# A change to a kernel

A Trainium2 kernel in raw Bass. Each change is traced through the code before it is run; then its result is given, and at the end why.

## The inputs

From the reference program:

~~~python
kernel_name = 'mk_conv_seq_d2_conv_nhwc256_r4_bc0e19'
~~~

The reference program's inputs, by name, type and shape:

~~~text
x: float32 [16, 56, 56, 64]
L0_conv_gamma: float32 [64]
L0_conv_beta: float32 [64]
L1_conv_n1_g: float32 [64]
L1_conv_n1_b: float32 [64]
L1_conv_n2_g: float32 [64]
L1_conv_n2_b: float32 [64]
L1_conv_w1: float32 [2, 8, 8, 8]
L1_conv_b1: float32 [2, 8, 8]
L1_conv_w2: float32 [2, 8, 8, 8]
L1_conv_b2: float32 [2, 8, 8]
L1_conv_mw1: float32 [64, 256]
L1_conv_mb1: float32 [256]
L1_conv_mw2: float32 [256, 64]
L1_conv_mb2: float32 [64]
~~~

## The kernel

This version passes the check below. Parts that the changes do not touch are left out, as marked.

~~~python
from contextlib import ExitStack
import numpy as np
import concourse.bass as bass
from concourse import mybir
F32 = mybir.dt.float32
F32R = mybir.dt.float32r
I32 = mybir.dt.int32
ALU = mybir.AluOpType
ACT = mybir.ActivationFunctionType
AX_X = mybir.AxisListType.X
B, H, W, C = 16, 56, 56, 64
N_TOK = B * H * W
NB = 8
BS = C // NB
HID = 4 * C
KF = H // 2 + 1
PAIRS = B // 2
ROWS = 2 * H
FREE = W * C
WP = W // 2
CH = C // 2
KR = 2 * KF
KHP = (KF + 1) // 2
SPEC = KF * KF
EPS_COV, EPS_LN, LAM = 1e-3, 1e-5, 0.01
HH = HID // 2
RSQRT_GUESS = 1597463007.0
SLICES = 7
SW = W // SLICES
S1, S2, L1, L2, INVW, TR, B_CHUNKS = 0, 8, 16, 24, 32, 40, 56
A_CHUNKS, C_CHUNKS = 14, 42
RING_A, RING_B, RING_C = 2, 4, 2
C_ACT, C_DVE = 28, 14
def first(i):
    return isinstance(i, int) and i == 0
def tr_at(k):
    return TR + k if k < 4 else TR + 4 + 2 * (k - 4)
def fin_at(k):
    return TR + 5 + 2 * k if k < 4 else TR + 8 + k
L1_DVE = (5, 7)
B_READERS = [("act",)] * B_CHUNKS
for _k in range(8):
    B_READERS[L2 + _k] = ("dve",)
    B_READERS[tr_at(_k)] = ("act", "dve")
    B_READERS[fin_at(_k)] = ("dve",)
for _k in L1_DVE:
    B_READERS[L1 + _k] = ("dve",)
def b_done(who, k):
    return sum(who in readers for readers in B_READERS[:k + 1])
B_ACT, B_DVE = (b_done(who, B_CHUNKS - 1) for who in ("act", "dve"))
X_BESIDE = {1: [[0], [], [1], []], 2: [[2], [], [3], []], 3: [[4], [5], [6], []]}
def lo_done(s):
    return 1 if s == 0 else 2 * s
def out_done(s):
    return C_DVE if s == SLICES - 1 else 2 * s + 3
def c_reader(k):
    if k == 0:
        return "dve", lo_done(0)
    s, j = (k - 1) // 6, (k - 1) % 6
    if j < 4:
        return "act", 4 * s + j + 1
    if j == 4 and s < SLICES - 1:
        return "dve", lo_done(s + 1)
    return "dve", out_done(s)
CONST_COLS = {"f1": 2 * KR, "f2": 4 * KF, "invw": 2 * 224, "invh": ROWS, "mask1": 128, "mask2": 128,
              "below": C, "minus": C, "ident": 128, "pilot": 128}
PARAM_COLS = {"w1": 256, "w2": 256, "mw1": HID, "mw2": 2 * 128, "beta": C, "g1": C, "b1": C, "mb2": C,
              "fb2": 256, "gamma": 1, "g2": 1, "b2": 1, "fb1": 2, "mb1": 2}
def offsets(cols):
    at, out = 0, {}
    for name, n in cols.items():
        out[name] = (at, at + n)
        at += n
    return out, at
def build(nc, x, consts, params, out):
# ... lines 76 to 79 left out
    with ExitStack() as ctx:
        def sb(name, shape, dtype=F32):
            return ctx.enter_context(nc.sbuf_tensor(name, shape, dtype))
        def sem(name):
            return ctx.enter_context(nc.semaphore(name))
        cst = sb("cst", [128, c_n])
        prm = sb("prm", [128, p_n])
        def cc(name, rows=128):
            return cst[0:rows, c_at[name][0]:c_at[name][1]]
        def pp(name, rows=128):
            return prm[0:rows, p_at[name][0]:p_at[name][1]]
# ... lines 91 to 99 left out
        CW = 130
# ... lines 101 to 104 left out
        fbuf = sb("fbuf", [ROWS, FREE])
        n2 = sb("n2", [ROWS, FREE])
# ... lines 107 to 117 left out
        stats = sb("stats", [ROWS, W, 6])
        small = sb("small", [ROWS, 10, W])
        psum = ctx.enter_context(nc.psum_tensor("psum", [128, 8, 512], F32))
# ... lines 121 to 141 left out
        DV_WEIGHTS = 7
        DV_MEAN = DV_WEIGHTS + 11
        DV_COV = DV_MEAN + 1
        DV_DIAG = DV_COV + 4 * (C - 1) - 1 + 3
        DV_W = DV_DIAG + 1 + 3 * 3 + 2
        DV_WY = DV_W + 2
        DV_ALL = DV_WY + 1
        PE_MEAN, PE_HB = 3, 4
# ... lines 150 to 156 left out
        ln_step = [sem("ln1_step"), sem("ln2_step")]
# ... lines 158 to 161 left out
        n2_ready, f_biased, hi_ready = sem("n2_ready"), sem("f_biased"), sem("hi_ready")
# ... lines 163 to 174 left out
        def bc(ap2, n):
            return ap2.unsqueeze(2).broadcast_to((ROWS, n, C))
        def row(name, n):
            return pp(name, ROWS).unsqueeze(1).broadcast_to((ROWS, n, C))
        def layer_1_parts(k):
            part, half, b = k // 4, k // 2 % 2, k % 2
            a, z = L1_PARTS[part]
            t = ring_b[k % RING_B][:, 0:(z - a) * KF]
            return [(o_v[C * b:C * b + C, half, s, a:z, :], t[C * s:C * s + C, :].rearrange("p (k w) -> p k w", w=KF),
                     pp("fb1")[C * s:C * s + C, half:half + 1]) for s in range(2)]
        def turn_copy(copy, v, k):
            w0, n = TURN_WP[k]
            t = ring_b[tr_at(k) % RING_B][64 * v:64 * v + KR, 0:n * 128].rearrange("p (w b c) -> p b w c", b=2, c=C)
            g = o_g[:].rearrange("p (w v c) -> p w v c", v=2, c=C)
            for b in range(2):
                last = copy(g[C * b:C * b + KR, w0:w0 + n, v, :], t[:, b])
            return last
        with nc.Block() as block:
            @block.sync
            def _(sp):
                def load_for_covariance():
                    sp.dma_start(xin[:], x_v[0]).then_inc(s_x0, 16)
                    sp.dma_start(cst[:], consts).then_inc(s_cst, 16)
                    sp.dma_start(ybuf[:], x_v[1]).then_inc(s_x1, 16)
                    sp.dma_start(prm[:], params).then_inc(s_prm, 16)
                    with sp.Fori(1, PAIRS // 2) as i:
                        for j in range(2):
                            sp.wait_ge(s_cent, 2 * i - 1 + j)
                            sp.dma_start(xbuf[j][:], x_v[bass.ds(2 * i + j, 1)].rearrange("o p f -> (o p) f")).then_inc(s_x[j], 16)
                def load(p):
                    src = x_v[p] if isinstance(p, int) else x_v[bass.ds(p, 1)].rearrange("o p f -> (o p) f")
                    sp.dma_start(xin[:], src).then_inc(x_in, 16)
                def store(p, s):
                    sp.wait_ge(c_dve, p * C_DVE + out_done(s))
                    o = out_v[p] if isinstance(p, int) else out_v[bass.ds(p, 1)].rearrange("o p f -> (o p) f")
                    sp.dma_start(o[:, s * SW * C:(s + 1) * SW * C], oslice[:, s % 2, :]).then_inc(stored[s % 2], 16)
                load_for_covariance()
                sp.wait_ge(s_cent, PAIRS - 1)
                load(0)
                sp.wait_ge(pe_a, 7)
                load(1)
                sp.wait_ge(pe_a, A_CHUNKS + 7)
                load(2)
                with sp.Fori(1, PAIRS - 2) as i:
                    sp.wait_ge(pe_a, (i + 1) * A_CHUNKS + 7)
                    load(i + 2)
                    for s in range(SLICES):
                        store(i - 1, s)
                for p in range(PAIRS - 3, PAIRS):
                    for s in range(SLICES):
                        store(p, s)
                sp.wait_ge(stored[0], 16 * 4 * PAIRS)
                sp.wait_ge(stored[1], 16 * 3 * PAIRS)
            @block.gpsimd
            def _(pool):
                for t in cent:
                    nc.gpsimd.memset(t[:].rearrange("p (w k) -> p w k", k=CW)[:, :, 2 * C:CW], 1.0).then_inc(s_ones, 1)
                nc.gpsimd.memset(neg_lam[:], -LAM).then_inc(s_ones, 1)
                nc.gpsimd.memset(wy[:], 0.0).then_inc(s_ones, 1)
                nc.gpsimd.memset(o_g[:], 0.0).then_inc(s_ones, 1)
                nc.gpsimd.memset(u_r[:], 0.0).then_inc(s_ones, 1)
                h3, y3, r3, f3 = (t.rearrange("p (w c) -> p w c", c=C) for t in (h_nat, ybuf[:], r_nat, fbuf[:]))
                def bias_h(i):
                    for k in range(1 if first(i) else 2):
                        h = h3[:, k * WP:(k + 1) * WP]
                        pool.wait_ge(n1_ready, i * 2 + k + (1 if first(i) else 0))
                        nc.gpsimd.tensor_tensor(h, h, row("b1", WP), ALU.add).then_inc(h_ready, 1)
                def residual(i):
                    if not isinstance(i, int) or i > 0:
                        pool.wait_ge(b_dve, i * B_DVE)
                    pool.wait_ge(h_ready, i * 2 + 1)
                    nc.gpsimd.tensor_tensor(r3, h3, y3, ALU.add).then_inc(r_ready, 1)
                def bias_f(i):
                    pool.wait_ge(n2_ready, 2 * i + 2)
                    nc.gpsimd.tensor_tensor(f3, f3, row("mb2", W), ALU.add).then_inc(f_biased, 1)
                def shrunk_sum(i):
                    for c in range(8):
                        half, k = c // 4, c % 4
                        n = L2_KP[k] * 128
                        pool.wait_ge(shrunk, i * 8 + c + 1)
                        yk = y_v[0:2 * KR, 4 * k:4 * k + L2_KP[k], :].rearrange("p k (m h j) -> p h k m j", h=2, j=CH)[:, half]
                        a, b = (m[:, c % L2_BUFS, 0:n].rearrange("p (k m j) -> p k m j", m=4, j=CH) for m in (over, under))
                        nc.gpsimd.tensor_tensor(yk, a, b, ALU.subtract).then_inc(y_ready, 1)
                pool.wait_ge(s_prm, 16)
                bias_h(0)
                pool.wait_ge(h0_half, 1)
                residual(0)
                shrunk_sum(0)
                bias_h(1)
                with pool.Fori(1, PAIRS - 1) as i:
                    residual(i)
                    bias_f(i - 1)
                    shrunk_sum(i)
                    bias_h(i + 1)
                residual(PAIRS - 1)
                bias_f(PAIRS - 2)
                shrunk_sum(PAIRS - 1)
                bias_f(PAIRS - 1)
            @block.vector
            def _(dve):
                def rsqrt_newton(r, v, t, link):
                    link(nc.vector.tensor_scalar(r.bitcast(I32), v.bitcast(I32), -0.5, RSQRT_GUESS, ALU.mult, ALU.add))
                    for _ in range(3):
                        link(nc.vector.tensor_tensor(t, r, r, ALU.mult))
                        link(nc.vector.scalar_tensor_tensor(t, v, -0.5, t, ALU.mult, ALU.mult))
                        link(nc.vector.scalar_tensor_tensor(r, t, 1.5, r, ALU.add, ALU.mult))
                def covariance_and_factor():
                    count = [0]
                    def link(ins, wait=True):
                        ins.then_inc(s_dve, 1)
                        count[0] += 1
                        if wait:
                            dve.wait_ge(s_dve, count[0])
# ... lines 288 to 291 left out
                    def centre(j, x_count, cent_count):
                        dve.wait_ge(s_x[j], x_count)
                        if cent_count is not None:
                            dve.wait_ge(s_gram, cent_count)
                        nc.vector.tensor_tensor(
                            cent[j][:].rearrange("p (w k) -> p w k", k=CW)[:, :, 0:2 * C].rearrange("p w (t c) -> p w t c", t=2),
                            xbuf[j][:].rearrange("p (w t c) -> p w t c", t=2, c=C),
                            pilot[0:ROWS, :].unsqueeze(1).unsqueeze(1).broadcast_to((ROWS, WP, 2, C)),
                            ALU.subtract).then_inc(s_cent, 1)
# ... lines 301 to 336 left out
                    for k in range(C - 1):
# ... lines 338 to 348 left out
                        link(nc.vector.scalar_tensor_tensor(
                            elim[:, (k + 1) % 2, k + 1:k + 1 + C], row_k[:, 1:C + 1], mult[:, k % 2:k % 2 + 1],
                            now[:, k + 1:k + 1 + C], ALU.mult, ALU.add), wait=False)
                    dve.wait_ge(s_dve, count[0])
                    for j in range(2):
# ... lines 354 to 357 left out
                    link(nc.vector.tensor_tensor(scol[:, 3:4], scol[:, 2:3], pp("gamma", C), ALU.mult))
                    link(nc.vector.tensor_scalar(ediag[:], elim[:, (C - 1) % 2, C:2 * C], scol[:, 3:4], None, ALU.mult))
                    assert count[0] == DV_W
                    dve.wait_ge(s_pe, PE_HB + C - 1 + 1)
                    dve.wait_ge(s_ones, MEMSETS)
                    link(nc.vector.tensor_copy(wy[0:C, 0:C], wt_ps))
                    link(nc.vector.tensor_copy(wy[C:2 * C, C:2 * C], wt_ps))
                    assert count[0] == DV_WY
                    dve.wait_ge(s_pe, PE_HB)
                    link(nc.vector.tensor_tensor(hbias[:], hb_ps, pp("mb1"), ALU.add))
                    assert count[0] == DV_ALL
                LN_LINKS = 17
                def stat_w(src, ws):
                    for w in ws:
                        last = nc.vector.bn_stats(stats[:, w, :], src[:, w * C:(w + 1) * C])
                    return last
                def mean_rstd(i, ln):
                    count = [1]
                    def link(ins):
                        ins.then_inc(ln_step[ln], 1)
                        count[0] += 1
                        return count[0]
                    def need(n):
                        dve.wait_ge(ln_step[ln], i * LN_LINKS + n)
                    need(1)
                    me, ve, mo, vo = (stats[:, :, j] for j in (1, 2, 4, 5))
                    mean, dev, var, rstd, t = (small[:, 5 * ln + j, :] for j in range(5))
                    a = link(nc.vector.tensor_tensor(dev, me, mo, ALU.subtract))
                    link(nc.vector.scalar_tensor_tensor(var, ve, C * EPS_LN, vo, ALU.add, ALU.add))
                    b = link(nc.vector.tensor_tensor(mean, me, mo, ALU.add))
                    need(a)
                    a = link(nc.vector.scalar_tensor_tensor(dev, dev, 0.25, dev, ALU.mult, ALU.mult))
                    need(b)
                    link(nc.vector.tensor_scalar(mean, mean, 0.5, None, ALU.mult))
                    need(a)
                    need(link(nc.vector.scalar_tensor_tensor(var, var, 1.0 / C, dev, ALU.mult, ALU.add)))
                    rsqrt_newton(rstd, var, t, lambda ins: need(link(ins)))
                    assert count[0] == LN_LINKS
                def norm_count(i, ln, n):
                    return i * (4 if ln == 0 else 2) + n
                def half_w(t, k):
                    return t[:, k * WP * C:(k + 1) * WP * C].rearrange("p (w c) -> p w c", c=C)
                def subtract_mean(src, dst, ln, k):
                    nc.vector.tensor_tensor(half_w(dst, k), half_w(src, k), bc(small[:, 5 * ln, k * WP:(k + 1) * WP], WP),
                                            ALU.subtract).then_inc(norm_step[ln], 1)
                def multiply_rstd(dst, i, ln, k):
                    dve.wait_ge(norm_step[ln], norm_count(i, ln, 2 * k + 1 if ln == 0 else k + 1))
                    return nc.vector.tensor_tensor(half_w(dst, k), half_w(dst, k),
                                                   bc(small[:, 5 * ln + 3, k * WP:(k + 1) * WP], WP), ALU.mult)
                def ln1_stats(i, parts):
                    dve.wait_ge(a_dve, (i + 1) * 7)
                    for q in parts:
                        last = stat_w(ybuf, range(7 * q, 7 * q + 7))
                        if q == 7:
                            last.then_inc(ln_step[0], 1)
                def ln1_subtract(i, k):
                    subtract_mean(ybuf, h_nat, 0, k)
                def ln1_rstd(i, k):
                    multiply_rstd(h_nat, i, 0, k).then_inc(norm_step[0], 1)
                def ln1_gain(i, k):
                    dve.wait_ge(norm_step[0], norm_count(i, 0, 2 * k + 2))
                    return nc.vector.tensor_tensor(half_w(h_nat, k), half_w(h_nat, k), row("g1", WP), ALU.mult)
                def ln1_last(i, k):
                    ln1_gain(i, k).then_inc(n1_ready, 1)
                def ln2(i):
                    mean_rstd(i, 1)
                    for k in range(2):
                        subtract_mean(fbuf, n2, 1, k)
                        multiply_rstd(n2, i, 1, k).then_inc(n2_ready, 1)
                def ev_whiten(i, ks):
                    if not isinstance(i, int) or i > 0:
                        dve.wait_ge(r_ready, i)
                    for k in ks:
                        dve.wait_ge(pe_a, i * A_CHUNKS + 7 + k + 1)
                        nc.vector.tensor_tensor(
                            ybuf[:, k * 512:(k + 1) * 512].rearrange("p (w c) -> p w c", c=C),
                            ring_a[(k + 7) % RING_A][0:ROWS, :].rearrange("p (w c) -> p w c", c=C),
                            row("beta", 8), ALU.add).then_inc(a_dve, 1)
                def ev_layer_1(i):
                    for k in L1_DVE:
                        dve.wait_ge(pe_b, i * B_CHUNKS + L1 + k + 1)
                        for dst, src, bias in layer_1_parts(k):
                            last = nc.vector.tensor_scalar(dst, src, bias, 0.0, ALU.add, ALU.max)
                        last.then_inc(b_dve, 1)
                def ev_layer_2(i, half, ks):
                    for k in ks:
                        c = 4 * half + k
                        dve.wait_ge(pe_b, i * B_CHUNKS + L2 + c + 1)
                        if c >= L2_BUFS or not isinstance(i, int) or i > 0:
                            dve.wait_ge(shrunk, i * 8 + c - L2_BUFS + 1)
                        n = L2_KP[k] * 128
                        nc.vector.tensor_tensor(
                            layer2[:, c % L2_BUFS, 0:n].rearrange("p (k m) -> p k m", m=128),
                            ring_b[c % RING_B][0:2 * KR, 0:n].rearrange("p (k m) -> p k m", m=128),
                            pp("fb2", 2 * KR)[:, 128 * half:128 * half + 128].unsqueeze(1).broadcast_to((2 * KR, n // 128, 128)),
                            ALU.add).then_inc(b_dve, 1)
                def ev_rest(i, s):
                    k = 0 if s == 0 else 5 + 6 * (s - 1)
                    dve.wait_ge(pe_c, i * C_CHUNKS + k + 1)
                    for v in range(2):
                        dve.wait_ge(hi_ready, i * 2 * SLICES + 2 * s + v + 1)
                        last = nc.vector.tensor_tensor(n2T[C * (1 - v):C * (1 - v) + C, v, :],
                                                       ring_c[k % RING_C][C * v:C * v + C, 0:4 * ROWS],
                                                       n2T[C * v:C * v + C, v, :].bitcast(F32), ALU.subtract)
                    last.then_inc(c_dve, 1)
                def ev_mlp(i, s):
                    k = 6 + 6 * s if s < SLICES - 1 else C_CHUNKS - 1
                    dve.wait_ge(pe_c, i * C_CHUNKS + k + 1)
                    if s == 0:
                        dve.wait_ge(f_biased, i + 1)
                    uses = 4 if s % 2 == 0 else 3
                    if s >= 2 or not isinstance(i, int) or i > 0:
                        dve.wait_ge(stored[s % 2], 16 * (i * uses + s // 2))
                    nc.vector.tensor_tensor(oslice[:, s % 2, :], ring_c[k % RING_C][0:ROWS, :],
                                            fbuf[:, s * SW * C:(s + 1) * SW * C], ALU.add).then_inc(c_dve, 1)
                def ev_turn(i, ks):
                    for k in ks:
                        dve.wait_ge(pe_b, i * B_CHUNKS + tr_at(k) + 1)
                        turn_copy(nc.vector.tensor_copy, 1, k).then_inc(b_dve, 1)
                def ev_inv_h(i, k):
                    if k == 0:
                        dve.wait_ge(r_ready, i + 1)
                    if k % 4 == 0 and not first(i):
                        dve.wait_ge(c_dve, (i - 1) * C_DVE + (out_done(3) if k == 0 else C_DVE))
                    at = fin_at(k)
                    dve.wait_ge(pe_b, i * B_CHUNKS + at + 1)
                    nc.vector.tensor_tensor(fbuf[:, k * 7 * C:(k + 1) * 7 * C], ring_b[at % RING_B][0:ROWS, 0:7 * C],
                                            r_nat[:, k * 7 * C:(k + 1) * 7 * C], ALU.add).then_inc(b_dve, 1)
                def ln2_stats(i, k):
                    dve.wait_ge(b_dve, i * B_DVE + b_done("dve", fin_at(k)))
                    last = stat_w(fbuf, range(7 * k, 7 * k + 7))
                    if k == 7:
                        last.then_inc(ln_step[1], 1)
                def step(i, ahead, behind):
                    def slice_(s, before, after):
                        before()
                        if behind and s < SLICES - 1:
                            ev_rest(i - 1, s + 1)
                        after()
                        if behind:
                            ev_mlp(i - 1, s)
                    def next_(what, *args):
                        if ahead:
                            what(i + 1, *args)
                    if behind:
                        for k in range(4, 8):
                            ln2_stats(i - 1, k)
                        ln2(i - 1)
                    ev_layer_1(i)
                    next_(ev_whiten, range(3))
                    if behind:
                        ev_rest(i - 1, 0)
                    slice_(0, lambda: next_(ev_whiten, [3, 4, 5]), lambda: next_(ev_whiten, [6]))
                    slice_(1, lambda: (ev_layer_2(i, 0, [0, 1]), next_(ln1_stats, [0]), ev_layer_2(i, 0, [2])),
                           lambda: (ev_layer_2(i, 0, [3]), next_(ln1_stats, [1])))
                    slice_(2, lambda: (next_(ln1_stats, [2]), ev_layer_2(i, 1, [0]), next_(ln1_stats, [3]),
                                       ev_layer_2(i, 1, [1, 2])),
                           lambda: (ev_layer_2(i, 1, [3]), next_(ln1_stats, [4])))
                    slice_(3, lambda: (next_(ln1_stats, [5, 6, 7]), next_(mean_rstd, 0)), lambda: next_(ln1_subtract, 0))
                    slice_(4, lambda: (next_(ln1_rstd, 0), next_(ln1_last, 0)), lambda: next_(ln1_subtract, 1))
                    slice_(5, lambda: (next_(ln1_rstd, 1), ev_turn(i, [0, 1, 2])),
                           lambda: (ev_turn(i, [3]), next_(ln1_last, 1)))
                    slice_(6, lambda: [(ev_turn(i, [4 + k]), ev_inv_h(i, k)) for k in range(3)],
                           lambda: (ev_turn(i, [7]), ev_inv_h(i, 3)))
                    for k in range(4, 8):
                        ev_inv_h(i, k)
                        ln2_stats(i, k - 4)
                def first_h():
                    for k in range(7):
                        ev_whiten(0, [k])
                        dve.wait_ge(a_dve, k + 1)
                        last = stat_w(ybuf, range(8 * k, 8 * k + 8))
                    last.then_inc(ln_step[0], 1)
                    mean_rstd(0, 0)
                    for k in range(2):
                        ln1_subtract(0, k)
                        ln1_rstd(0, k)
                        if k == 0:
                            ln1_last(0, 0)
                    ln1_gain(0, 1).then_inc(h0_step, 1)
                    dve.wait_ge(h0_step, 1)
                    nc.vector.tensor_tensor(half_w(h_nat, 1), half_w(h_nat, 1), row("b1", WP), ALU.add).then_inc(h0_half, 1)
                covariance_and_factor()
                first_h()
                step(0, True, False)
                with dve.Fori(1, PAIRS - 1) as i:
                    step(i, True, True)
                step(PAIRS - 1, False, True)
                for k in range(4, 8):
                    ln2_stats(PAIRS - 1, k)
                ln2(PAIRS - 1)
                ev_rest(PAIRS - 1, 0)
                for s in range(SLICES):
                    if s < SLICES - 1:
                        ev_rest(PAIRS - 1, s + 1)
                    ev_mlp(PAIRS - 1, s)
            @block.tensor
            def _(pe):
                def covariance():
                    pe.wait_ge(s_cst, 16)
                    pe.wait_ge(s_x0, 16)
                    nc.tensor.matmul(pil, cc("pilot", ROWS), xin[:, 0:C], start=True, stop=True).then_inc(s_pilot, 1)
                    def gram_tile(j, count, first):
                        pe.wait_ge(s_cent, count)
                        for w in range(WP):
                            last = nc.tensor.matmul(gram, cent[j][:, w * CW:w * CW + 2 * C], cent[j][:, w * CW:w * CW + CW],
                                                    start=(first and w == 0), stop=False, skip_group_check=True)
                        last.then_inc(s_gram, 1)
                    gram_tile(0, 1, True)
                    gram_tile(1, 2, False)
                    with pe.Fori(1, PAIRS // 2) as i:
                        for j in range(2):
                            gram_tile(j, 2 * i + 1 + j, False)
                    pe.wait_ge(s_dve, DV_WEIGHTS + 3)
                    nc.tensor.matmul(row_ps, gtmp[:, C:C + 1], ident[0:C, 0:C], start=True, stop=True).then_inc(s_pe, 1)
                    pe.wait_ge(s_dve, DV_WEIGHTS + 4)
                    nc.tensor.matmul(outer_ps, rowd[:, 0:C], rowd[:, 0:C], start=True, stop=True).then_inc(s_pe, 1)
                    pe.wait_ge(s_dve, DV_WEIGHTS + 6)
                    nc.tensor.matmul(mcol_ps, rowd[:, 2 * C:4 * C], ident[0:1, 0:1], start=True, stop=True).then_inc(s_pe, 1)
                    pe.wait_ge(s_prm, 16)
                    pe.wait_ge(s_dve, DV_MEAN)
                    for m in range(2):
                        last = nc.tensor.matmul(hb_ps[:, m:m + 1], pp("mw1", C)[:, HH * m:HH * m + HH], pp("b2", C),
                                                start=True, stop=True)
                    last.then_inc(s_pe, 1)
# ... lines 583 to 598 left out
                def free_b(i, k):
                    j = k - RING_B
                    if j < 0:
                        if isinstance(i, int) and i == 0:
                            return ring_b[k % RING_B]
                        i, j = i - 1, j + B_CHUNKS
                    if "act" in B_READERS[j]:
                        pe.wait_ge(b_act, i * B_ACT + b_done("act", j))
                    if "dve" in B_READERS[j]:
                        pe.wait_ge(b_dve, i * B_DVE + b_done("dve", j))
                    return ring_b[k % RING_B]
                def free_c(i, k):
# ... lines 611 to 622 left out
                    return ring_c[k % RING_C]
                def transpose_x(i, ks):
                    if 0 in ks:
                        pe.wait_ge(x_in, 16 * i + 16)
                    for k in ks:
                        if k >= RING_A:
                            pe.wait_ge(a_act, i * 7 + k - RING_A + 1)
                        elif not isinstance(i, int) or i > 0:
                            pe.wait_ge(a_dve, i * 7 - RING_A + k + 1)
                        t = ring_a[k % RING_A]
                        for j in range(4):
                            w = 4 * k + j
                            last = nc.tensor.transpose(t[:, j * ROWS:(j + 1) * ROWS], xin[:, w * 128:w * 128 + 128],
                                                       ident[0:ROWS, 0:ROWS])
                        last.then_inc(pe_a, 1)
                def whiten(i, ks):
                    pe.wait_ge(a_act, i * 7 + 7)
                    for k in ks:
                        if k + 7 - RING_A >= 7:
                            pe.wait_ge(a_dve, i * 7 + k - RING_A + 1)
                        t = ring_a[(k + 7) % RING_A]
                        for j in range(4):
                            w = 4 * k + j
                            last = nc.tensor.matmul(t[0:ROWS, j * 128:(j + 1) * 128], xT[:, w * ROWS:(w + 1) * ROWS],
                                                    wy[:], start=True, stop=True)
                        last.then_inc(pe_a, 1)
                def dft_h(i):
                    pe.wait_ge(h_ready, i * 2 + 1)
                    if isinstance(i, int) and i == 0:
                        pe.wait_ge(h0_half, 1)
                    for k in range(8):
                        t = free_b(i, S1 + k)
                        for j in range(4):
                            last = nc.tensor.matmul(t[0:ROWS, j * 2 * KR:(j + 1) * 2 * KR], h_w[:, :, 4 * k + j],
                                                    cc("f1", ROWS), start=True, stop=True)
                        last.then_inc(pe_b, 1)
                def dft_w(i):
                    pe.wait_ge(b_act, i * B_ACT + b_done("act", S2 - 1))
                    for k in range(8):
                        t = free_b(i, S2 + k)
                        for j in range(min(4, KF - 4 * k)):
                            last = nc.tensor.matmul(t[:, j * 4 * KF:(j + 1) * 4 * KF], u_r[0:ROWS, (4 * k + j) * 128:(4 * k + j + 1) * 128],
                                                    cc("f2", ROWS), start=True, stop=True)
                        last.then_inc(pe_b, 1)
                def layer_1(i):
                    for k in range(8):
                        part, half, b = k // 4, k // 2 % 2, k % 2
                        pe.wait_ge(b_act, i * B_ACT + b_done("act", S2 + 3 if part == 0 else L1 - 1))
                        t = free_b(i, L1 + k)
                        a, z = L1_PARTS[part]
                        nc.tensor.matmul(t[:, 0:(z - a) * KF], w1s[:, 128 * half:128 * half + 128],
                                         p_v[:, b, half, a:z, :].rearrange("p k w -> p (k w)"),
                                         start=True, stop=True).then_inc(pe_b, 1)
                def layer_2(i, half, k):
                    if half == 0 and k == 0:
                        pe.wait_ge(b_act, i * B_ACT + b_done("act", L2 - 1))
                        pe.wait_ge(b_dve, i * B_DVE + b_done("dve", L2 - 1))
                    t = free_b(i, L2 + 4 * half + k)
                    for j in range(L2_KP[k]):
                        kh = 2 * (4 * k + j)
                        last = nc.tensor.matmul(t[0:2 * KR, j * 128:j * 128 + 128],
                                                o_g[:, (half * KF + kh) * KR:(half * KF + kh + 2) * KR],
                                                w2s[:, 128 * half:128 * half + 128], start=True, stop=True)
                    last.then_inc(pe_b, 1)
                def inverse(r, n):
                    table = cc("invw", n * KR)[:, 224 * r:224 * r + 224]
                    return table if n == 2 else table.rearrange("p (w m) -> p w m", m=4)[:, :, 0:2]
                def inv_w(i, ks):
                    for k in ks:
                        pe.wait_ge(y_ready, i * 8 + 4 + k // 2 + 1)
                        t = free_b(i, INVW + k)
                        for j in range(min(2, KHP - 2 * k)):
                            kp = 2 * k + j
                            n = min(2, KF - 2 * kp)
                            for r in range(2):
                                last = nc.tensor.matmul(t[:, j * 224:j * 224 + n * 112],
                                                        y_v[0:n * KR, kp, 128 * r:128 * r + 128],
                                                        inverse(r, n), start=(r == 0), stop=(r == 1))
                        last.then_inc(pe_b, 1)
                def turn(i, ks):
                    pe.wait_ge(b_act, i * B_ACT + b_done("act", TR - 1))
                    for k in ks:
                        t = free_b(i, tr_at(k))
                        w0, n = TURN_WP[k]
                        for j in range(n):
                            last = nc.tensor.transpose(t[:, j * 128:j * 128 + 128],
                                                       u_r[:, (w0 + j) * 128:(w0 + j + 1) * 128], ident)
                        last.then_inc(pe_b, 1)
                def inv_h(i, k):
                    pe.wait_ge(b_act, i * B_ACT + b_done("act", tr_at(k)))
                    pe.wait_ge(b_dve, i * B_DVE + b_done("dve", tr_at(k)))
                    t = free_b(i, fin_at(k))
                    nc.tensor.matmul(t[0:ROWS, 0:7 * C], cc("invh", GR), o_g[0:GR, k * 7 * C:(k + 1) * 7 * C],
                                     start=True, stop=True).then_inc(pe_b, 1)
                def transpose_n(i, s):
                    k = 0 if s == 0 else 5 + 6 * (s - 1)
                    if s == 0:
                        pe.wait_ge(n2_ready, 2 * i + 1)
                    if s == 3:
                        pe.wait_ge(n2_ready, 2 * i + 2)
                    t = free_c(i, k)
                    for j in range(4):
                        w = 4 * s + j
                        last = nc.tensor.transpose(t[:, j * ROWS:(j + 1) * ROWS], n2[:, w * 128:w * 128 + 128],
                                                   ident[0:ROWS, 0:ROWS])
                    last.then_inc(pe_c, 1)
                def mlp(i, s, fill):
# ... lines 730 to 742 left out
                    fill(3)
                    k = 6 + 6 * s if s < SLICES - 1 else C_CHUNKS - 1
                    t = free_c(i, k)
                    pe.wait_ge(c_act, i * C_ACT + 4 * s + 4)
                    for w in range(SW):
                        at, zeros = (w * C, 32) if w < SW - 1 else (w * C - 32, 0)
                        for m in range(2):
                            last = nc.tensor.matmul(t[0:ROWS, at:at + 96],
                                                    hid[:, m, w % 2, (w // 2) * ROWS:(w // 2 + 1) * ROWS],
                                                    pp("mw2")[:, 128 * m + zeros:128 * m + zeros + 96],
                                                    start=(w == 0 and m == 0), stop=(w == SW - 1 and m == 1),
                                                    skip_group_check=True)
                    last.then_inc(pe_c, 1)
                def step(i, ahead, ahead2, behind):
                    def slice_(s, fill):
                        if behind:
                            mlp(i - 1, s, fill)
                        else:
                            for j in range(4):
                                fill(j)
                    def whiten_next(j):
                        if ahead and j < 3:
                            whiten(i + 1, [4 + j])
                    def and_x(s, what):
                        def both(j):
                            what(j)
                            if ahead2:
                                transpose_x(i + 2, X_BESIDE[s][j])
                        return both
                    dft_h(i)
                    dft_w(i)
                    layer_1(i)
                    if behind:
                        transpose_n(i - 1, 0)
                    if ahead:
                        whiten(i + 1, range(4))
                    slice_(0, whiten_next)
                    slice_(1, and_x(1, lambda j: layer_2(i, 0, j)))
                    slice_(2, and_x(2, lambda j: layer_2(i, 1, j)))
                    slice_(3, and_x(3, lambda j: inv_w(i, [j])))
                    slice_(4, lambda j: inv_w(i, [4 + j]))
                    slice_(5, lambda j: turn(i, [j]))
                    slice_(6, lambda j: (turn(i, [4 + j]), inv_h(i, j)))
                    for k in range(4, 8):
                        inv_h(i, k)
                covariance()
                factor()
                pe.wait_ge(s_dve, DV_WY)
                pe.wait_ge(s_ones, MEMSETS)
                whiten(0, range(7))
                transpose_x(1, range(7))
                step(0, True, True, False)
# ... lines 795 to 798 left out
                transpose_n(PAIRS - 1, 0)
                for s in range(SLICES):
                    mlp(PAIRS - 1, s, lambda j: None)
            @block.scalar
            def _(act):
                def ev_x(i, ks):
                    for k in ks:
                        act.wait_ge(pe_a, i * A_CHUNKS + k + 1)
                        nc.scalar.activation(xT[:, k * 4 * ROWS:(k + 1) * 4 * ROWS], ring_a[k % RING_A][:, 0:4 * ROWS],
                                             ACT.Identity, bias=negm[:]).then_inc(a_act, 1)
                def ev_dft_h(i):
                    for k in range(8):
                        act.wait_ge(pe_b, i * B_CHUNKS + S1 + k + 1)
                        nc.scalar.copy(u_v[:, :, 4 * k:4 * k + 4],
                                       ring_b[k % RING_B][0:ROWS, 0:8 * KR].rearrange("p (j m) -> p m j", j=4)
                                       ).then_inc(b_act, 1)
                def ev_dft_w(i):
                    for k in range(8):
                        act.wait_ge(pe_b, i * B_CHUNKS + S2 + k + 1)
                        n = min(4, KF - 4 * k)
                        t = ring_b[k % RING_B][:, 0:n * 4 * KF].rearrange("p (k s h w) -> p s h k w", s=2, h=2, w=KF)
                        for b in range(2):
                            for s in range(2):
                                last = nc.scalar.copy(p_v[C * s:C * s + C, b, :, 4 * k:4 * k + n, :],
                                                      t[C * b:C * b + C, s])
                        last.then_inc(b_act, 1)
                def ev_layer_1(i):
                    for k in range(8):
                        if k not in L1_DVE:
                            act.wait_ge(pe_b, i * B_CHUNKS + L1 + k + 1)
                            for dst, src, bias in layer_1_parts(k):
                                last = nc.scalar.activation(dst, src, ACT.Relu, bias=bias)
                            last.then_inc(b_act, 1)
                def ev_inv_w(i, ks):
                    for k in ks:
                        act.wait_ge(pe_b, i * B_CHUNKS + INVW + k + 1)
                        if k < 7:
                            src = ring_b[k % RING_B][:, 0:448].rearrange("p (j w m) -> p w j m", j=2, m=4)
                            dst = r_v[:, :, 8 * k:8 * k + 8].rearrange("p w (j m) -> p w j m", m=4)
                        else:
                            src = ring_b[k % RING_B][:, 0:112].rearrange("p (w m) -> p w m", m=2)
                            dst = r_v[:, :, 8 * k:8 * k + 2]
                        nc.scalar.copy(dst, src).then_inc(b_act, 1)
                def ev_turn(i, ks):
                    for k in ks:
                        act.wait_ge(pe_b, i * B_CHUNKS + tr_at(k) + 1)
                        turn_copy(nc.scalar.copy, 0, k).then_inc(b_act, 1)
                def ev_n2(i, s):
                    k = 0 if s == 0 else 5 + 6 * (s - 1)
                    act.wait_ge(pe_c, i * C_CHUNKS + k + 1)
                    for v in range(2):
                        nc.scalar.copy(n2T[C * v:C * v + C, v, :],
                                       ring_c[k % RING_C][C * v:C * v + C, 0:4 * ROWS]).then_inc(hi_ready, 1)
                def gelu(i, s, fill):
                    for q in range(4):
                        k = 1 + 6 * s + q
                        act.wait_ge(pe_c, i * C_CHUNKS + k + 1)
                        nc.scalar.activation(hid[:, q % 2, q // 2, :], ring_c[k % RING_C][:, 0:4 * ROWS], ACT.Gelu,
                                             bias=hbias[:, q % 2:q % 2 + 1]).then_inc(c_act, 1)
                        if q % 2 == 0:
                            fill(q // 2)
                    fill(2)
                    if s < SLICES - 1:
                        ev_n2(i, s + 1)
                    fill(3)
                def shrink(i, c):
                    n = L2_KP[c % 4] * 128
                    v = layer2[:, c % L2_BUFS, 0:n]
                    act.wait_ge(b_dve, i * B_DVE + b_done("dve", L2 + c))
                    if c >= L2_BUFS or not isinstance(i, int) or i > 0:
                        act.wait_ge(y_ready, i * 8 + c - L2_BUFS + 1)
                    nc.scalar.activation(over[:, c % L2_BUFS, 0:n], v, ACT.Relu, bias=neg_lam[0:2 * KR, :])
                    nc.scalar.activation(under[:, c % L2_BUFS, 0:n], v, ACT.Relu, bias=neg_lam[0:2 * KR, :],
                                         scale=-1.0).then_inc(shrunk, 1)
                def step(i, ahead2, behind):
                    def slice_(s, fill):
                        if behind:
                            gelu(i - 1, s, fill)
                        else:
                            for j in range(4):
                                fill(j)
                    def x_next(s, j):
                        if ahead2:
                            ev_x(i + 2, X_BESIDE[s][j])
                    def shrink_late(s, j):
                        x_next(s, j)
                        c = 4 * (s - 1) + j - 1
                        if c >= 0:
                            shrink(i, c)
                    def first_inv_w(j):
                        if j == 0:
                            shrink(i, 7)
                        ev_inv_w(i, [j])
                        x_next(3, j)
                    ev_dft_h(i)
                    ev_dft_w(i)
                    ev_layer_1(i)
                    if behind:
                        ev_n2(i - 1, 0)
                    slice_(0, lambda j: None)
                    slice_(1, lambda j: shrink_late(1, j))
                    slice_(2, lambda j: shrink_late(2, j))
                    slice_(3, first_inv_w)
                    slice_(4, lambda j: ev_inv_w(i, [4 + j]))
                    slice_(5, lambda j: ev_turn(i, [j]))
                    slice_(6, lambda j: ev_turn(i, [4 + j]))
# ... lines 905 to 918 left out
GR = C + KR
L2_KP = [4, 4, 4, KHP - 12]
L2_BUFS = 2
MEMSETS = 6
L1_PARTS = [(0, 15), (15, KF)]
TURN_WP = [(7 * (k // 2) + (0 if k % 2 == 0 else 4), 4 if k % 2 == 0 else 3) for k in range(8)]
# ... lines 925 to 927 left out
    def put(name, m):
        c[:m.shape[0], at[name][0]:at[name][1]] = m.reshape(m.shape[0], -1)
# ... lines 930 to 976 left out
def layout(i):
    at, n = offsets(PARAM_COLS)
    p = np.zeros((128, n), np.float32)
    def put(name, m):
        p[:m.shape[0], at[name][0]:at[name][1]] = m.reshape(m.shape[0], -1)
    def rows(v):
        return np.broadcast_to(v.reshape(1, -1), (128, v.size))
    G = CH // BS
# ... lines 985 to 999 left out
    put("mw1", np.tile(i["L1_conv_mw1"], (2, 1)))
# ... lines 1001 to 1010 left out
    put("g2", np.tile(i["L1_conv_n2_g"], 2).reshape(128, 1))
    put("b2", np.tile(i["L1_conv_n2_b"], 2).reshape(128, 1))
# ... lines 1013 to 1016 left out
def kernel(**inputs):
    import numpy as _np
    import concourse.bacc as _bacc
    from concourse.bass_utils import run_bass_kernel_spmd as _run
    i = {k: _np.asarray(v) for k, v in inputs.items()}
    arrays = {"x_dram": _np.ascontiguousarray(i["x"]), "consts_dram": constants(), "params_dram": layout(i)}
    nc = _bacc.Bacc("TRN2", target_bir_lowering=False, num_devices=1)
    aps = {k: nc.dram_tensor(k, v.shape, F32, kind="ExternalInput").ap() for k, v in arrays.items()}
    out = nc.dram_tensor("out_dram", (B, H, W, C), F32, kind="ExternalOutput").ap()
    build(nc, aps["x_dram"], aps["consts_dram"], aps["params_dram"], out)
    r = _run(nc, [arrays], core_ids=[0])
    return r.results[0]["out_dram"]
~~~

## The check

Each version is built for the chip and then run in the instruction-level simulator with its race detector on. The run must end, and the outputs must be finite and agree with the reference within bounds. A version can fail by a data race, a semaphore race, a deadlock, NaN or inf, wrong values, a read of memory that it has not written, or a refusal by the build. The simulator fills memory that was never written with NaN and refuses most reads of bytes that still belong to an earlier tile.

## Change 1, to the kernel above

~~~diff
--- before.py
+++ after.py
@@ -33,6 +33,8 @@
 C_ACT, C_DVE = 28, 14
 def first(i):
     return isinstance(i, int) and i == 0
+def last_pair(i):
+    return isinstance(i, int) and i == PAIRS - 1
 def tr_at(k):
     return TR + k if k < 4 else TR + 4 + 2 * (k - 4)
 def fin_at(k):
@@ -245,8 +247,14 @@
                     pool.wait_ge(h_ready, i * 2 + 1)
                     nc.gpsimd.tensor_tensor(r3, h3, y3, ALU.add).then_inc(r_ready, 1)
                 def bias_f(i):
-                    pool.wait_ge(n2_ready, 2 * i + 2)
-                    nc.gpsimd.tensor_tensor(f3, f3, row("mb2", W), ALU.add).then_inc(f_biased, 1)
+                    if last_pair(i):
+                        for k in range(2):
+                            pool.wait_ge(n2_ready, 2 * i + k + 1)
+                            f = f3[:, k * WP:(k + 1) * WP]
+                            nc.gpsimd.tensor_tensor(f, f, row("mb2", WP), ALU.add).then_inc(f_biased, 1)
+                    else:
+                        pool.wait_ge(n2_ready, 2 * i + 2)
+                        nc.gpsimd.tensor_tensor(f3, f3, row("mb2", W), ALU.add).then_inc(f_biased, 1)
                 def shrunk_sum(i):
                     for c in range(8):
                         half, k = c // 4, c % 4
@@ -371,17 +379,18 @@
                     for w in ws:
                         last = nc.vector.bn_stats(stats[:, w, :], src[:, w * C:(w + 1) * C])
                     return last
-                def mean_rstd(i, ln):
+                def mean_rstd(i, ln, half=None):
                     count = [1]
+                    ws = slice(0, W) if half is None else slice(WP * half, WP * half + WP)
                     def link(ins):
                         ins.then_inc(ln_step[ln], 1)
                         count[0] += 1
                         return count[0]
                     def need(n):
-                        dve.wait_ge(ln_step[ln], i * LN_LINKS + n)
+                        dve.wait_ge(ln_step[ln], i * LN_LINKS + n + (LN_LINKS if half == 1 else 0))
                     need(1)
-                    me, ve, mo, vo = (stats[:, :, j] for j in (1, 2, 4, 5))
-                    mean, dev, var, rstd, t = (small[:, 5 * ln + j, :] for j in range(5))
+                    me, ve, mo, vo = (stats[:, ws, j] for j in (1, 2, 4, 5))
+                    mean, dev, var, rstd, t = (small[:, 5 * ln + j, ws] for j in range(5))
                     a = link(nc.vector.tensor_tensor(dev, me, mo, ALU.subtract))
                     link(nc.vector.scalar_tensor_tensor(var, ve, C * EPS_LN, vo, ALU.add, ALU.add))
                     b = link(nc.vector.tensor_tensor(mean, me, mo, ALU.add))
@@ -465,6 +474,8 @@
                     dve.wait_ge(pe_c, i * C_CHUNKS + k + 1)
                     if s == 0:
                         dve.wait_ge(f_biased, i + 1)
+                    if s == 3 and last_pair(i):
+                        dve.wait_ge(f_biased, i + 2)
                     uses = 4 if s % 2 == 0 else 3
                     if s >= 2 or not isinstance(i, int) or i > 0:
                         dve.wait_ge(stored[s % 2], 16 * (i * uses + s // 2))
@@ -486,7 +497,7 @@
                 def ln2_stats(i, k):
                     dve.wait_ge(b_dve, i * B_DVE + b_done("dve", fin_at(k)))
                     last = stat_w(fbuf, range(7 * k, 7 * k + 7))
-                    if k == 7:
+                    if k == 7 or k == 3 and last_pair(i):
                         last.then_inc(ln_step[1], 1)
                 def step(i, ahead, behind):
                     def slice_(s, before, after):
@@ -500,14 +511,14 @@
                         if ahead:
                             what(i + 1, *args)
                     if behind:
-                        for k in range(4, 8):
+                        for k in range(1, 8):
                             ln2_stats(i - 1, k)
                         ln2(i - 1)
+                    next_(ev_whiten, [0, 1])
                     ev_layer_1(i)
-                    next_(ev_whiten, range(3))
                     if behind:
                         ev_rest(i - 1, 0)
-                    slice_(0, lambda: next_(ev_whiten, [3, 4, 5]), lambda: next_(ev_whiten, [6]))
+                    slice_(0, lambda: next_(ev_whiten, [2, 3, 4, 5]), lambda: next_(ev_whiten, [6]))
                     slice_(1, lambda: (ev_layer_2(i, 0, [0, 1]), next_(ln1_stats, [0]), ev_layer_2(i, 0, [2])),
                            lambda: (ev_layer_2(i, 0, [3]), next_(ln1_stats, [1])))
                     slice_(2, lambda: (next_(ln1_stats, [2]), ev_layer_2(i, 1, [0]), next_(ln1_stats, [3]),
@@ -517,11 +528,44 @@
                     slice_(4, lambda: (next_(ln1_rstd, 0), next_(ln1_last, 0)), lambda: next_(ln1_subtract, 1))
                     slice_(5, lambda: (next_(ln1_rstd, 1), ev_turn(i, [0, 1, 2])),
                            lambda: (ev_turn(i, [3]), next_(ln1_last, 1)))
-                    slice_(6, lambda: [(ev_turn(i, [4 + k]), ev_inv_h(i, k)) for k in range(3)],
-                           lambda: (ev_turn(i, [7]), ev_inv_h(i, 3)))
+                    def end_of_filter(ks):
+                        for k in ks:
+                            ev_turn(i, [4 + k])
+                            ev_inv_h(i, k)
+                            if not ahead and k > 0:
+                                ln2_stats(i, k - 1)
+                                if k == 3:
+                                    ln2_stats(i, 3)
+                    slice_(6, lambda: end_of_filter([0, 1, 2]), lambda: end_of_filter([3]))
+                    if ahead:
+                        ev_inv_h(i, 4)
+                        ln2_stats(i, 0)
+                        for k in range(5, 8):
+                            ev_inv_h(i, k)
+                def last_mlp(i):
+                    mean_rstd(i, 1, 0)
+                    subtract_mean(fbuf, n2, 1, 0)
+                    multiply_rstd(n2, i, 1, 0).then_inc(n2_ready, 1)
+                    ev_rest(i, 0)
                     for k in range(4, 8):
                         ev_inv_h(i, k)
-                        ln2_stats(i, k - 4)
+                    ev_rest(i, 1)
+                    ln2_stats(i, 4)
+                    ln2_stats(i, 5)
+                    ev_mlp(i, 0)
+                    ln2_stats(i, 6)
+                    ln2_stats(i, 7)
+                    mean_rstd(i, 1, 1)
+                    ev_rest(i, 2)
+                    ev_mlp(i, 1)
+                    subtract_mean(fbuf, n2, 1, 1)
+                    multiply_rstd(n2, i, 1, 1).then_inc(n2_ready, 1)
+                    ev_rest(i, 3)
+                    ev_mlp(i, 2)
+                    for s in range(3, SLICES):
+                        if s < SLICES - 1:
+                            ev_rest(i, s + 1)
+                        ev_mlp(i, s)
                 def first_h():
                     for k in range(7):
                         ev_whiten(0, [k])
@@ -543,14 +587,7 @@
                 with dve.Fori(1, PAIRS - 1) as i:
                     step(i, True, True)
                 step(PAIRS - 1, False, True)
-                for k in range(4, 8):
-                    ln2_stats(PAIRS - 1, k)
-                ln2(PAIRS - 1)
-                ev_rest(PAIRS - 1, 0)
-                for s in range(SLICES):
-                    if s < SLICES - 1:
-                        ev_rest(PAIRS - 1, s + 1)
-                    ev_mlp(PAIRS - 1, s)
+                last_mlp(PAIRS - 1)
             @block.tensor
             def _(pe):
                 def covariance():
@@ -770,12 +807,16 @@
                                 transpose_x(i + 2, X_BESIDE[s][j])
                         return both
                     dft_h(i)
+                    if ahead:
+                        whiten(i + 1, [0])
                     dft_w(i)
+                    if ahead:
+                        whiten(i + 1, [1])
                     layer_1(i)
                     if behind:
                         transpose_n(i - 1, 0)
                     if ahead:
-                        whiten(i + 1, range(4))
+                        whiten(i + 1, [2, 3])
                     slice_(0, whiten_next)
                     slice_(1, and_x(1, lambda j: layer_2(i, 0, j)))
                     slice_(2, and_x(2, lambda j: layer_2(i, 1, j)))
~~~

### Trace

1. The hunks, in order.
   - `last_pair(i)`: true only for the Python int 7.
   - Pool `bias_f`: for pair 7, two halves of `fbuf`, each with its own `n2_ready` wait and `f_biased` increment.
   - `mean_rstd`: optional `half`, slicing `stats` and `small`, with `need` raised by 17 for half 1.
   - `ev_mlp`: extra `f_biased` wait at s = 3 of pair 7.
   - `ln2_stats`: extra `ln_step[1]` increment at k = 3 of pair 7.
   - DVE `step`: LN2 statistics 1..7 instead of 4..7 at the start; `ev_whiten` split [0,1], [2..5], [6], with [0,1] ahead of `ev_layer_1`.
   - DVE step end: `end_of_filter`, a new tail, and `last_mlp`, which replaces the old epilogue.
   - PE `step`: whiten chunks 0 and 1 moved beside `dft_h` and `dft_w`, using `ring_a`, `pe_a`.

2. `bias_f` counts. Pairs 0..6 give `f_biased` = 7. Pair 7 adds 8 after `n2_ready` ≥ 15 and 9 after `n2_ready` ≥ 16. `ev_mlp(7,0)` waits for 8 and `ev_mlp(7,3)` for 9. Slices 0..2 read tokens 0..23, inside half 0 (0..27); slice 3 reads 24..31 and waits for both. Slices 4..6 follow that wait on the DVE queue. For pairs 0..6, `ev_mlp(i,0)` needs i + 1, as before.

3. Can Pool's half-0 write race a DVE read of unbiased `fbuf`? `n2_ready` 15 comes from `multiply_rstd(n2, i, 1, 0)`, which waits `norm_step[1]` ≥ 15, raised by the half-0 subtract's completion. Statistics 0..3 precede it, and `mean_rstd` waited on the increment of the last one. Later DVE work, `ev_inv_h(7,4..7)` and `ln2_stats(7,4..7)`, touches tokens 28..55 only. `n2_ready` 16 follows the second subtract in the same manner, so half 1 is closed. The GpSimd operands are SBUF, and each core stays in its own partitions.

4. `ln_step[1]`. Pairs 0..6 leave 7·17 = 119. `ln2_stats(7,3)` makes 120 and `need(1)` of half 0 asks 120. Sixteen links reach 136, the last one waited for. `ln2_stats(7,7)` makes 137; half 1's `need(1)` asks 119+1+17 = 137, and its end asks 153. The internal `count[0] == LN_LINKS` assertion still sees 17. Does the k = 3 increment fire for another pair? In `k == 7 or k == 3 and last_pair(i)`, `and` binds first, and the loop register is no int, so it does not.

5. Slices of `small` and `stats`. `slice(0,28)` and `slice(28,56)` match the token halves, since k = 0..3 writes w = 0..27. `half_w` and `bc(small[..., k*WP:(k+1)*WP])` read exactly those columns. Half 1 therefore neither overwrites nor needs half 0's mean and rstd. `slice` is the Python builtin; the local helper is `slice_`.

6. Are all eight statistics made once per pair? Pair 0: `step(0)` has `ahead`, so k = 0 comes after `ev_inv_h(0,4)`; `step(1)` does 1..7. A middle pair is the same, and pair 6's 1..7 fall in `step(7)`. Pair 7: `end_of_filter` runs statistics 0 at k = 1, 1 at k = 2, 2 and 3 at k = 3; `last_mlp` does 4..7. `stats` is shared with LN1, but `mean_rstd(i+1, 0)` runs in slice 3 and waits through its last link before statistics 0 of LN2 in the tail. The next LN1 statistics come in slice 1 of the next step, after `ln2`.

7. Waits on `b_dve`. The chunks are tr(4)=44, fin(0)=45, 46, 47, 48, 49, tr(7)=50, fin(3)=51, fin(4..7)=52..55. DVE keeps that order in both tails, so each `b_done("dve", fin_at(k))` names the right eviction. Overwriting `fbuf`: `ev_inv_h(7,0)` waits `c_dve` ≥ 6·14+9 = 93, which `ev_mlp(6,3)` supplies; `ev_inv_h(7,4)` waits 98, supplied by `ev_mlp(6,6)` at the end of slice 6, before `last_mlp`.

8. Does `last_mlp` deadlock with PE, given that `ev_rest(7,0)` precedes `ev_inv_h(7,4..7)`? PE issues `inv_h(7,4..7)` before `transpose_n(7,0)`. Their `free_b` calls need the readers of chunks 48..51, all served by `ev_turn` and `end_of_filter` before `last_mlp`. PE therefore passes without the late evictions. `transpose_n(7,0)` needs `n2_ready` 15, already issued. No later chunk reuses `ring_b`.

9. Order inside `last_mlp`. The `c_dve` sequence is rest 0, rest 1, mlp 0, rest 2, mlp 1, rest 3, mlp 2, rest 4, mlp 3, and so on, which matches `lo_done` and `out_done` (mlp 0 third, mlp 1 fifth, mlp 2 seventh). `transpose_n(7,1)` and `(7,2)` read w pairs 4..11, tokens below 24, and need half 0 only. `transpose_n(7,3)` reads tokens 24..31 and waits `n2_ready` ≥ 16. DVE issues that after `ev_mlp(7,1)` (chunk 12) and before `ev_rest(7,3)` (chunk 17), so chunk 12 must not depend on chunk 17. The chunk numbering and the `pe_c` counts place 12 first. The interior of `mlp` is partly left out; `c_reader` supports this order.

10. Overwriting `n2` for pair 7: PE's transposes of pair 6 end at chunk 35, and `ev_mlp(6,6)` waited for chunk 41. Both halves are safe.

11. The moved whitening. `whiten(i+1,[0])` waits `a_act` ≥ (i+1)·7+7, so xT is complete. It writes `ring_a[1]`, last holding transpose chunk 5, evicted under that count; k = 1 writes `ring_a[0]`, last chunk 6, likewise. For k = 2, `a_dve` ≥ (i+1)·7+1 is supplied by `ev_whiten` 0; k = 3 needs 2, from `ev_whiten` 1. Both precede `ev_layer_1` on DVE. k = 4 in slice 0 needs 3, from the [2..5] group placed after `ev_rest(i-1,0)`.

12. Can the new placement close a cycle? DVE `ev_whiten(i+1,0)` needs `r_ready` ≥ i+1. `residual(i)` needs `b_dve` of pair i-1 and `h_ready`, all earlier. It needs `pe_a` from a whiten behind `dft_h(i)`, whose `free_b` waits want the previous pair's readers and ACT. Chunk 1 lies behind `dft_w(i)`, freed by ACT only. `layer_1` on PE waits on no DVE eviction of this pair. `transpose_n(i-1,0)` needs `n2_ready`, issued by `ln2` before `ev_whiten`. At i = 0, `whiten(1,[0])` wants `a_act` 14. ACT's opening lines are left out, but PE's `transpose_x(1, range(7))` already required 12 before `dft_h(0)`, so ACT's `ev_x` for pair 1 starts ahead of `ev_dft_h`.

13. Early `ybuf` writes: `ev_whiten(i+1,0)` waits `r_ready`, so Pool's read by `residual(i)` has completed. `pe_a` order remains transposes i+1, whitens i+1, transposes i+2, so SP's load thresholds and ACT's overwrite of xT keep their meaning.

14. Weighing: every moved read has its producer and its wait. The riskiest new access is Pool's half-0 write into `fbuf` while DVE still fills and measures half 1; disjoint tokens and `pool.wait_ge(n2_ready, 2 * i + k + 1)` close it. The remaining doubt is in the unprinted parts of `mlp` and the ACT driver. The forecast is a pass.

Verdict before the run: it passes the check (chance of passing: 88 in 100).

### Result

The version passed the check.

## Why change 1 passed

A near version deadlocked:

~~~text
DeadlockException: Deadlock detected!
simulate(): machine quiescent with 38 timeline(s) still parked — deadlock:
  core 0 I-197: parked on SemWait { wait: SyncWait { sync_type: semaphore, id: 120, ant_name: Some("c_dve"), wait_mode: sem_ge_imm, wait_value: Some(101), wait_reg: None }, receive_overhead_ns: 0 }
  core 0 I-2171: parked on SemWait { wait: SyncWait { sync_type: semaphore, id: 133, ant_name: Some("f_biased"), wait_mode: sem_ge_imm, wait_value: Some(8), wait_reg: None }, receive_overhead_ns: 11 }
[cut]
~~~

From that version to this one:

~~~diff
--- before.py
+++ after.py
@@ -34,4 +34,6 @@
 def first(i):
     return isinstance(i, int) and i == 0
+def last_pair(i):
+    return isinstance(i, int) and i == PAIRS - 1
 def tr_at(k):
     return TR + k if k < 4 else TR + 4 + 2 * (k - 4)
@@ -246,6 +248,12 @@
                     nc.gpsimd.tensor_tensor(r3, h3, y3, ALU.add).then_inc(r_ready, 1)
                 def bias_f(i):
-                    pool.wait_ge(n2_ready, 2 * i + 2)
-                    nc.gpsimd.tensor_tensor(f3, f3, row("mb2", W), ALU.add).then_inc(f_biased, 1)
+                    if last_pair(i):
+                        for k in range(2):
+                            pool.wait_ge(n2_ready, 2 * i + k + 1)
+                            f = f3[:, k * WP:(k + 1) * WP]
+                            nc.gpsimd.tensor_tensor(f, f, row("mb2", WP), ALU.add).then_inc(f_biased, 1)
+                    else:
+                        pool.wait_ge(n2_ready, 2 * i + 2)
+                        nc.gpsimd.tensor_tensor(f3, f3, row("mb2", W), ALU.add).then_inc(f_biased, 1)
                 def shrunk_sum(i):
                     for c in range(8):
@@ -467,4 +475,6 @@
                     if s == 0:
                         dve.wait_ge(f_biased, i + 1)
+                    if s == 3 and last_pair(i):
+                        dve.wait_ge(f_biased, i + 2)
                     uses = 4 if s % 2 == 0 else 3
                     if s >= 2 or not isinstance(i, int) or i > 0:
@@ -488,5 +498,5 @@
                     dve.wait_ge(b_dve, i * B_DVE + b_done("dve", fin_at(k)))
                     last = stat_w(fbuf, range(7 * k, 7 * k + 7))
-                    if k == 7 or k == 3 and isinstance(i, int) and i == PAIRS - 1:
+                    if k == 7 or k == 3 and last_pair(i):
                         last.then_inc(ln_step[1], 1)
                 def step(i, ahead, behind):
~~~

The riskiest place is DVE's `last_mlp`. It issues `ev_mlp(i, 0)` before the half-1 `multiply_rstd(n2, i, 1, 1).then_inc(n2_ready, 1)`. For pair 7, `ev_mlp` waits `f_biased` ≥ 8, so Pool must supply the eighth increment from the first half alone. Here it does: `pool.wait_ge(n2_ready, 2 * i + k + 1)` asks 15 for k = 0, which the half-0 multiply provides. That half covers tokens 0..27, and slices 0..2 read 0..23. Slice 3 reads 24..31, so it has the added wait for 9, issued after the half-1 multiply.

In the near version `bias_f(7)` was one instruction behind `n2_ready` ≥ 16. DVE stood at `f_biased` ≥ 8, Pool needed 16, and only DVE's later half-1 multiply could give it: a cycle. The message shows a wait for `f_biased` 8, which in the printed code only `ev_mlp(7, 0)` makes. The wait for `c_dve` 101 is likely SP's `store(7, 0)`, since 7·14 + 3 = 101; it is a consequence. The rule comes from the code: a queue parked on a wait cannot issue the later instruction that would satisfy it.

The trace in hindsight. The forecast was right. Step 2 decided it: it pairs Pool's eighth increment with `n2_ready` 15 and matches tokens to slices. The trace never asked whether `ev_mlp(7, 0)`, placed before the half-1 multiply, could deadlock. Steps 3 and 14 treat the split only as a race risk, and step 8 tests the late `ev_inv_h` calls instead. Recounted: 120, 136, 137 and 153 in step 4; 93 and 98 in step 7; chunks 12 and 17 in step 9. Step 9 rested partly on the left-out `mlp`, and step 12 on ACT's left-out opening: `a_act` ≥ 12 is shown required before `dft_h(0)`, while 14 was inferred. The pass settles both for the simulator; the chip was not run.

To carry over. When a consumer is moved ahead of the second half of a split producer on one queue, check that any helper engine between them signals after the first half alone, and that the first slice crossing into the second half waits for the second signal.
